# A change to a kernel

A Trainium2 kernel in raw Bass. Each change is traced through the code before it is run; then its result is given, and at the end why.

## The inputs

From the reference program:

~~~python
kernel_name = 'mk_flamingo_gated_d2_seqx_r4_555cb6'
~~~

The reference program's inputs, by name, type and shape:

~~~text
x: float32 [1, 2048, 256]
ctx_768: float32 [1, 1601, 192]
g_xattn: float32 [2]
g_ffn: float32 [2]
L0_xattn_Wq: float32 [256, 256]
L0_xattn_bq: float32 [256]
L0_xattn_Wkv: float32 [512, 192]
L0_xattn_bkv: float32 [512]
L0_xattn_Wo: float32 [256, 256]
L0_xattn_bo: float32 [256]
L0_ffn_gate_w: float32 [8, 256]
L0_ffn_shared_gate: float32 [512, 256]
L0_ffn_shared_up: float32 [512, 256]
L0_ffn_shared_down: float32 [256, 512]
L0_ffn_r_gate: float32 [8, 512, 256]
L0_ffn_r_up: float32 [8, 512, 256]
L0_ffn_r_down: float32 [8, 256, 512]
L1_xattn_Wq: float32 [256, 256]
L1_xattn_bq: float32 [256]
L1_xattn_Wk: float32 [192, 256]
L1_xattn_bk: float32 [256]
L1_xattn_Wv: float32 [192, 256]
L1_xattn_bv: float32 [256]
L1_xattn_W1: float32 [256, 512]
L1_xattn_b1: float32 [512]
L1_xattn_W2: float32 [512, 256]
L1_xattn_b2: float32 [256]
L1_ffn_Wg: float32 [256, 8]
L1_ffn_bg: float32 [8]
L1_ffn_W1: float32 [8, 256, 512]
L1_ffn_b1: float32 [8, 512]
L1_ffn_W2: float32 [8, 512, 256]
L1_ffn_b2: float32 [8, 256]
L1_ffn_gamma: float32 [256]
L1_ffn_beta: float32 [256]
~~~

## The kernel

This version passes the check below. Parts that the changes do not touch are left out, as marked.

~~~python
from contextlib import ExitStack
import concourse.bass as bass
from concourse import mybir
F32 = mybir.dt.float32
BF16 = mybir.dt.bfloat16
I32 = mybir.dt.int32
U32 = mybir.dt.uint32
ALU = mybir.AluOpType
ACT = mybir.ActivationFunctionType
AX = mybir.AxisListType
P = 128
S, D = 2048, 256
M, C = 1601, 192
H, DH = 16, 16
F, E = 512, 8
EPS = 1e-5
SCALE = 1.0 / DH ** 0.5
NT = S // P
KD = D // P
NC = -(-M // P)
MP = NC * P
CH = C // 2
QB = 512
NB = S // QB
TB = QB // P
HG = 4
NG = H // HG
KB = MP // 4
KLAST = M - 3 * KB
VW = 32
# ... lines 31 to 49 left out
        self.mlp = n == 1
# ... lines 51 to 55 left out
def build(nc, a, out):
    ctx = ExitStack()
    with ctx:
# ... lines 59 to 61 left out
        k_img = [nc.dram_tensor(f"k_img{l}", [3, DH, H, MP], BF16).ap() for l in range(2)]
        q_img = [nc.dram_tensor(f"q_img{l}", [3, DH, H, S], BF16).ap() for l in range(2)]
# ... lines 64 to 67 left out
        xn = sb("xn", [P, NT, D])
# ... lines 69 to 94 left out
        w1 = sb("w1", [P, KD, 2 * D])
        b1 = sb("b1", [P, 4])
        w2 = sb("w2", [P, 4, D])
        b2 = sb("b2", [P, 2, D])
        rw = sb("rw", [P, KD, E])
        rb = sb("rb", [P, E])
        stats = sb("stats", [P, 2 * TB, 6])
        mv = sb("mv", [P, 2 * TB, 2])
# ... lines 103 to 106 left out
        rstd = root_bits[:, :].bitcast(F32)
# ... lines 108 to 151 left out
        sums, at = view(work, at, [QB])
        o_norm, at = view(work, at, [2, QB])
        oT, at = view(work, at, [KD, QB])
        hidT, at = view(work, at, [4, QB])
# ... lines 156 to 174 left out
        for L in layers:
# ... lines 176 to 214 left out
        lg = sb("lg", [P, NT, E])
# ... lines 216 to 231 left out
        ps = ctx.enter_context(nc.psum_tensor("ps", [P, 8, 512], F32))
        sems = {}
        def sem(name):
            if name not in sems:
                sems[name] = nc.alloc_semaphore(name)
            return sems[name]
# ... lines 238 to 273 left out
        def norm_sums(out, sq, c):
            for t in range(4):
                for k in range(KD):
                    last = nc.tensor.matmul(out[0:c, t * H:(t + 1) * H], sq[:, k, t * c:(t + 1) * c],
                                            head_rows[:, :], start=(k == 0), stop=(k == KD - 1),
                                            skip_group_check=True)
            return last
        def store_parts(eng, img, parts, cols, rev, done):
            for j in range(3):
                eng.dma_start(img[2 - j if rev else j].rearrange("(k e) h s -> (e h) k s", k=KD)[:, :, cols],
                              parts[j]).then_inc(done, 16)
        def load_k2(eng, l, g, done):
            rows = k_img[l].rearrange("j d h s -> (j d) h s")
            for i, kj, _, n in RUNS:
                eng.dma_start(k2[i * DH:(i + n) * DH, HG * g:HG * g + HG, :],
                              rows[kj * DH:(kj + n) * DH, HG * g:HG * g + HG, :]).then_inc(done, 16)
# ... lines 290 to 293 left out
        vbank = [(3, 0, 1)[c % 3] for c in range(4)] + [(0, 1, 3)[(c - 4) % 3] for c in range(4, NC)]
# ... lines 295 to 299 left out
        def copy_v(c, bank):
            return nc.scalar.activation(v_aug[:, c, :, 0:DH], ps[:, bank, 0:D].rearrange("p (h d) -> p h d", d=DH),
                                        ACT.Copy)
        def pad_v(chain):
            chain(nc.gpsimd.memset(v_aug[:, :, :, DH:VW], 0.0))
            chain(nc.gpsimd.memset(v_aug[:, 0:NC - 1, :, DH:DH + 1], 1.0))
            chain(nc.gpsimd.memset(v_aug[0:M - (NC - 1) * P, NC - 1, :, DH:DH + 1], 1.0))
# ... lines 307 to 323 left out
        def consts_pool(pool):
# ... lines 325 to 334 left out
                           allow_small_or_imprecise_dtypes=True)
            nc.gpsimd.iota(iota_turn[:, :].rearrange("p (k t) -> p k t", t=NT), pattern=[[0, 2], [1, NT]], base=1,
                           channel_multiplier=0,
                           allow_small_or_imprecise_dtypes=True)
            nc.gpsimd.iota(own_row[:, :], pattern=[[P, 2]], base=0, channel_multiplier=1,
                           allow_small_or_imprecise_dtypes=True)
            nc.gpsimd.iota(pad_row[:, :], pattern=[[0, 1]], base=2 * S + 1, channel_multiplier=1,
# ... lines 342 to 351 stand in the diff
                                         ALU.logical_shift_right))
            step(nc.vector.tensor_scalar(root_bits[:, 0:n], half_bits[:, 0:n], -1.0, float(0x5F3759DF), ALU.mult,
                                         ALU.add))
            for _ in range(3):
                step(nc.vector.tensor_tensor(newton[:, 0:n], rstd[:, 0:n], rstd[:, 0:n], ALU.mult))
                step(nc.vector.tensor_tensor(newton[:, 0:n], newton[:, 0:n], var_h[:, 0:n], ALU.mult))
                step(nc.vector.scalar_tensor_tensor(out=rstd[:, 0:n], in0=newton[:, 0:n], scalar=1.5,
                                                    in1=rstd[:, 0:n], op0=ALU.add, op1=ALU.mult))
        def norm_rows(step, src, dst, n=TB):
            for t in range(n):
                last = nc.vector.bn_stats(stats[:, t, :], src(t))
            step(last)
            norm_root(step, n)
            for t in range(n):
                last = nc.vector.tensor_scalar(dst(t), src(t), mv[:, t, 0:1], rstd[:, t:t + 1], ALU.subtract,
                                               ALU.mult)
            return last
        def norm_scales(step, last, n, scale, shift):
            step(last)
            norm_root(step, n)
            nc.vector.tensor_copy(scale, rstd[:, 0:n])
            return nc.vector.scalar_tensor_tensor(out=shift, in0=mv[:, 0:n, 0], scalar=-1.0, in1=rstd[:, 0:n],
                                                  op0=ALU.mult, op1=ALU.mult)
        def layer(L):
            l = L.n
            NTL, T = L.tiles, L.slots
            s_w, s_xn, s_rs, s_m1p = sem(f"attn_weights{l}"), sem(f"xn{l}"), sem(f"rest{l}"), sem(f"mid_parts{l}")
# ... lines 379 to 384 left out
            s_k2, s_q2 = [sem(f"k2_in{l}_{g}") for g in range(NG)], [sem(f"q2_in{l}_{g}") for g in range(NG)]
# ... lines 386 to 392 left out
            def load_q2(eng, at, g, done=None):
                cols = bass.ds(at, QB)
                rows = q_img[l].rearrange("r d h s -> (r d) h s")
                for i, _, qj, n in RUNS:
                    eng.dma_start(q2[i * DH:(i + n) * DH, HG * g:HG * g + HG, :],
                                  rows[qj * DH:(qj + n) * DH, HG * g:HG * g + HG, cols]
                                  ).then_inc(done or s_q2[g], 16)
                eng.dma_start(q2[ROWS:ROWS + SHIFT, HG * g:HG * g + HG, :],
                              shift_dram[l][:, HG * g:HG * g + HG, cols]).then_inc(done or s_q2[g], 16)
            with nc.Block() as block:
                @block.sync
                def _(sp):
                    def store(n):
# ... lines 406 to 408 left out
                        store_parts(sp, (k_img if kind == "k" else q_img)[l],
                                    [part[n % PARTS][j][:, :, 0:w] for j in range(3)],
                                    slice(b * w, (b + 1) * w), kind == "q", s_po[n % PARTS])
                    if l == 0:
# ... lines 413 to 418 left out
                        for i, cols in enumerate([slice(0, 2 * KB), slice(2 * KB, M)]):
                            for k in range(2):
                                sp.dma_start(ctxT[0:CH, k, cols], a["ctxT"][k * CH:(k + 1) * CH, cols]
# ... lines 422 to 434 left out
                    if L.mlp:
                        sp.dma_start(w1[:, :, :], a["w1"].rearrange("(k p) n -> p k n", p=P)).then_inc(s_w, 16)
                        sp.dma_start(b1[:, :], a["b1"]).then_inc(s_w, 16)
                        sp.dma_start(w2[:, :, :], a["w2"].rearrange("(k p) n -> p k n", p=P)).then_inc(s_w, 16)
                    else:
                        sp.dma_start(w2[:, 0:KD, :], a["wo"].rearrange("(k p) n -> p k n", p=P)).then_inc(s_w, 16)
                    for i in range(2):
                        sp.dma_start(b2[:, i, :], spread(a[f"bo{l}"], D)).then_inc(s_w, 16)
                    sp.dma_start(rw[:, :, :], a[f"rw{l}"].rearrange("(k p) n -> p k n", p=P)).then_inc(s_rw, 16)
                    if l == 1:
                        sp.dma_start(rb[:, :], spread(a["rb1"], E)).then_inc(s_rw, 16)
# ... lines 446 to 458 left out
                    sp.wait_ge(s_w, 16 * (5 if L.mlp else 3))
# ... lines 460 to 596 left out
                def _(dve):
# ... lines 598 to 604 left out
                    def item(n):
# ... lines 606 to 620 left out
                        nc.vector.tensor_tensor(part[i][2][:, :, 0:w], rest[:, :, 0:w], part[i][1][:, :, 0:w],
                                                ALU.subtract).then_inc(s_sp, 1)
# ... lines 623 to 670 left out
            with nc.Block() as block:
# ... lines 672 to 674 left out
                def _(sp):
                    with asked(sp):
                        for i in range(PARTS):
                            sp.wait_ge(s_po[i], stored(i, len(items)))
                        for g in range(1, NG):
                            load_k2(sp, l, g, s_ku)
                        sp.wait_ge(s_q2[0], 16 * 4)
                        def load_head(h):
                            for i, _, qj, n in RUNS:
                                sp.dma_start(q_head[i * DH:(i + n) * DH, :],
                                             q_img[l].rearrange("r d h s -> (r d) h s")
                                             [qj * DH:(qj + n) * DH, bass.ds(h, 1), :]
# ... lines 687 to 701 left out
                def _(pe):
                    with asked(pe):
                        keys_in(pe, [0])
                        pe.wait_ge(s_ku, 48 * (NG - 1))
# ... lines 706 to 724 left out
                def _(dve):
                    with asked(dve):
                        def head(h, first):
# ... lines 728 to 738 left out
                            nc.vector.tensor_tensor(max_rest, max_full, max_parts[0], ALU.subtract).then_inc(s_m2, 1)
# ... lines 740 to 742 left out
                            nc.vector.tensor_tensor(max_parts[2], max_rest, max_parts[1], ALU.subtract
                                                    ).then_inc(s_mo, 1)
                        head(0, True)
                        with dve.Fori(1, H) as h:
                            head(h, False)
            s_qk, s_exp, s_pv, s_u = sem(f"scores{l}"), sem(f"exps{l}"), sem(f"pv{l}"), sem(f"pv_copied{l}")
            s_copy, s_inv = sem(f"pv_saved{l}"), sem(f"sums_inverted{l}")
            s_ends, s_img = sem(f"x_normed{l}"), sem(f"rows_in_dram{l}")
# ... lines 751 to 756 stand in the diff
            s_oh, s_cnt, s_tok = sem(f"onehot{l}"), sem(f"counts{l}"), sem(f"tokens_in_tiles{l}")
            s_row, s_list = sem(f"tokens_in_rows{l}"), sem(f"lists{l}")
            s_mx, s_ex, s_xs = sem(f"tops{l}"), sem(f"top_exp{l}"), sem(f"rows_scaled{l}")
            s_sg, s_sa, s_hm, s_sd, s_sy, s_sx = (sem(f"shared_up{l}"), sem(f"shared_act{l}"), sem(f"shared_hidden{l}"),
                                                  sem(f"shared_down{l}"), sem(f"shared_out{l}"), sem(f"shared_added{l}"))
            s_kp, s_kf, s_kh, s_ks, s_kn = (sem(f"k1_projected{l}"), sem(f"k1_full{l}"), sem(f"k1_high{l}"),
# ... lines 763 to 765 left out
            NO = 2 + (4 if L.mlp else 0)
            NU = NO + 3
            GP = 3
            def use(b, k):
                return (b - 1) * NU + k + 1
# ... lines 771 to 780 left out
            with nc.Block() as block:
                @block.tensor
                def _(pe):
                    def scores(b, w):
                        g, c = divmod(w, NC)
# ... lines 786 to 789 left out
                        for half in range(2):
                            u = 2 * w + half
# ... lines 792 to 795 left out
                            for j in range(2):
                                h = HG * g + 2 * half + j
                                for i in range(4):
                                    at = c * P + i * VW
                                    last = nc.tensor.matmul(ps[i * VW:(i + 1) * VW, buf + j, :],
                                                            k2[0:ROWS + SHIFT, h, at:at + VW], q2[0:ROWS + SHIFT, h, :],
                                                            start=True, stop=True, skip_group_check=True)
                            last.then_inc(s_qk, 1)
                    def weigh(b, w):
                        g, c = divmod(w, NC)
                        pe.wait_ge(s_exp, b * STEPS + 2 * w + 2)
                        if c == 0 and not (b == 0 and g < 2):
                            pe.wait_ge(s_u, b * NG + g - 1)
                            if b and g == 1:
                                pe.wait_ge(s_read7, use(b, NO - 1))
                            if b and g == 3:
                                pe.wait_ge(s_read7, use(b, NU - 1))
                        for j in range(HG):
                            last = nc.tensor.matmul(ps[j * VW:(j + 1) * VW, 6 + g % 2, :], v_aug[:, c, HG * g + j, :],
                                                    probs[(b * STEPS + 2 * w + j // 2) % RING][:, j % 2, :],
                                                    start=(c == 0), stop=(c == NC - 1),
                                                    skip_group_check=True)
                        last.then_inc(s_pv, 1)
                    def hidden(b, f, n):
                        if f == 0:
                            for i in range(2):
                                pe.wait_ge(s_oc[i], (b + 1) * 16 * HG * NG // 2)
                        pe.wait_ge(s_read7, n - 1)
                        for k in range(KD):
                            last = nc.tensor.matmul(ps[:, 7, :], w1[:, k, f * P:(f + 1) * P], oT[:, k, :],
                                                    start=(k == 0), stop=(k == KD - 1))
                        last.then_inc(s_full7, 1)
                    def output(b, pair, half, n):
                        if half == 0:
                            for i in range(2):
                                pe.wait_ge(s_oc[i], (b + 1) * 16 * HG * NG // 2)
# ... lines 832 to 837 stand in the diff
                                                    skip_group_check=True)
                        if half == 1:
                            last.then_inc(s_full7, 1)
                    def tail(b, w):
                        k = 4 if L.mlp else 0
                        if L.mlp and 6 <= w < 10:
                            hidden(b - 1, w - 6, use(b, w - 6))
                        elif 10 <= w < 14:
                            pair, half = divmod(w - 10, 2)
                            output(b - 1, pair, half, use(b, k + pair))
                    def turn(b, k, out):
                        for t in range(TB):
                            last = nc.tensor.transpose(out[:, t * P:(t + 1) * P],
                                                       xn[:, b * TB + t, k * P:(k + 1) * P], ident[:, :])
                        return last
                    def logits(b, out):
                        for t in range(TB):
                            for k in range(KD):
                                last = nc.tensor.matmul(out[:, t * E:(t + 1) * E], rxT[l][b][k][:, t * P:(t + 1) * P],
                                                        rw[:, k, :], start=(k == 0), stop=(k == KD - 1),
                                                        skip_group_check=True)
                        return last
                    def route(b, w):
                        if w == 30:
                            pe.wait_ge(s_u, b * NG + 2)
                            pe.wait_ge(s_ends, b)
                            turn(b - 1, 0, ps[:, 7, :]).then_inc(s_full7, 1)
                        elif w == 32:
                            pe.wait_ge(s_read7, use(b, NO))
                            turn(b - 1, 1, ps[:, 7, :]).then_inc(s_full7, 1)
                        elif w == 34:
                            pe.wait_ge(s_read7, use(b, NO + 1))
                            logits(b - 1, ps[:, 7, :]).then_inc(s_full7, 1)
                    pe.wait_ge(s_rw, 16 * (1 + l))
                    for b in range(NB):
                        for w in range(NG * NC):
                            scores(b, w)
                            n = b * NG * NC + w - LAG
                            if n >= 0:
                                weigh(*divmod(n, NG * NC))
                            if b:
                                tail(b, w)
                                route(b, w)
                    for w in range(NG * NC - LAG, NG * NC):
                        weigh(NB - 1, w)
                    def last_turn():
                        pe.wait_ge(s_ends, NB)
                        pe.wait_ge(s_u, NB * NG - 1)
                        for k in range(KD):
                            last = turn(NB - 1, k, ps[:, 5 + k, :])
                        last.then_inc(s_rt, 1)
# ... lines 889 to 913 left out
                    def shared_down(b):
                        if b == 0:
                            pe.wait_ge(s_read7, use(NB, NO - 1))
# ... lines 917 to 926 left out
                    def k_item(n):
                        for ko in range(KD):
                            if n:
                                pe.wait_ge(s_kh, (n - 1) * KD + ko + 1)
                            project_k(1, ko, n, (7, 5)[ko]).then_inc(s_kp, 1)
                    def k_norm(n):
# ... lines 933 to 954 stand in the diff
                        last_logits()
                        counts()
                        lists()
                    else:
                        pe.wait_ge(s_se, 48)
                        for f in range(3):
                            shared_up(0, f)
                        tail(NB, 10)
                        tail(NB, 11)
                        shared_up(0, 3)
                        tail(NB, 12)
                        tail(NB, 13)
# ... lines 967 to 993 left out
                def _(act):
                    for b in range(NB):
                        for u in range(STEPS):
                            w, half = divmod(u, 2)
# ... lines 998 to 1001 left out
                            if half == 0 and b * NG * NC + w >= RING // 2:
                                act.wait_ge(s_pv, b * NG * NC + w - RING // 2 + 1)
                            nc.scalar.activation(probs[(b * STEPS + u) % RING], ps[:, buf:buf + 2, :],
                                                 ACT.Exp, scale=SCALE).then_inc(s_exp, 1)
                    def last_turn():
                        act.wait_ge(s_rt, 1)
# ... lines 1008 to 1066 left out
                def _(dve):
                    tg = tgate[:, l:l + 1]
                    chain = Chain(dve, f"route_chain{l}")
                    def step(_):
                        dve.drain()
                    def group(b, g):
                        n = b * NG + g + 1
                        dve.wait_ge(s_pv, b * NG * NC + NC * (g + 1))
                        nc.vector.tensor_copy(pv_sb, ps[:, 6 + g % 2, :]).then_inc(s_copy, 1)
                        nc.vector.stream_shuffle(out=sums, in_=ps[:, 6 + g % 2, :], mask=[DH] * VW).then_inc(s_u, 1)
                        dve.wait_ge(s_u, n)
                        nc.vector.reciprocal(sums, sums).then_inc(s_inv, 1)
                        dve.wait_ge(s_copy, n)
                        dve.wait_ge(s_inv, n)
                        if g >= 2 or not (b == 0):
# ... lines 1082 to 1101 stand in the diff
                            rows = x[:, now * TB + 2 * pair:now * TB + 2 * pair + 2, :]
                            nc.vector.scalar_tensor_tensor(out=rows, in0=y_tmp.rearrange("p (t d) -> p t d", d=D),
                                                           scalar=tg, in1=rows, op0=ALU.mult,
                                                           op1=ALU.add).then_inc(s_xup[pair], 1)
                            dve.wait_ge(s_xup[pair], now + 1)
                            k += 1
                        if first_group is not None:
                            group(first_group, 0)
                        def tile(tensor):
                            return lambda t: tensor[:, now * TB + t, :]
                        norm_rows(step, tile(x), tile(xn)).then_inc(s_ends, 1)
                    def turned(b):
                        for k in range(KD):
                            dve.wait_ge(s_full7, use(b + 1, NO + k))
                            nc.vector.tensor_copy(rxT[l][b][k], ps[:, 7, :]).then_inc(s_read7, 1)
                    def route(b):
                        ts = range(b * TB, (b + 1) * TB)
                        rows = slice(b * TB, (b + 1) * TB)
                        if b < NB - 1:
                            dve.wait_ge(s_full7, use(b + 1, NO + 2))
                        else:
                            dve.wait_ge(s_lg, 1)
# ... lines 1124 to 1129 stand in the diff
                        if b < NB - 1:
                            last.then_inc(s_read7, 1)
                        step(last)
                        for t in ts:
                            last = nc.vector.max(mx[:, t, :], lg[:, t, :])
                        step(last)
                        for t in ts:
                            last = nc.vector.max_index(ix[:, t, :], mx[:, t, :], lg[:, t, :])
                        step(last)
                        if l == 1:
                            nc.vector.tensor_tensor(wts[:, 2, rows], mx[:, rows, 1], mx[:, rows, 0], ALU.subtract)
                        step(nc.vector.tensor_copy(ixf[:, rows, :], ix[:, rows, :]))
                        for k in range(L.top):
# ... lines 1143 to 1149 left out
                    for b in range(NB):
                        if b == 0:
                            group(b, 0)
                        else:
                            tail(b, b - 1, b)
                        group(b, 1)
                        if b:
# ... lines 1157 to 1163 stand in the diff
                    chain(nc.vector.reciprocal(wts[:, 2, :], wts[:, 1, :]))
                    if l == 1:
                        chain(nc.vector.tensor_tensor(wts[:, 1, :], wts[:, 0, :], wts[:, 2, :], ALU.mult))
                    else:
                        for t in range(NT):
                            last = nc.vector.tensor_scalar(xn[:, t, :], xn[:, t, :], wts[:, 2, t:t + 1], None, ALU.mult)
                        last.then_inc(s_xs, 1)
# ... lines 1171 to 1176 left out
                    while step_ < T:
                        nc.vector.tensor_copy(scan[1 - i][:, 0:step_, :], scan[i][:, 0:step_, :])
                        chain(nc.vector.tensor_tensor(scan[1 - i][:, step_:T, :], scan[i][:, step_:T, :],
                                                      scan[i][:, 0:T - step_, :], ALU.add))
                        i, step_ = 1 - i, 2 * step_
                    incl, other = scan[i], scan[1 - i]
                    chain(nc.vector.tensor_scalar(padi[:, 0, :], incl[:, T - 1, :], float(P - 1), None, ALU.add))
# ... lines 1184 to 1188 left out
                    while step_ < E:
                        nc.vector.tensor_copy(ends[1 - j][:, 0:step_], ends[j][:, 0:step_])
                        chain(nc.vector.tensor_tensor(ends[1 - j][:, step_:E], ends[j][:, step_:E],
                                                      ends[j][:, 0:E - step_], ALU.add))
                        j, step_ = 1 - j, 2 * step_
                    end = ends[j]
                    chain(nc.vector.tensor_tensor(padc[:, 1, :], end[:, :], padc[:, 0, :], ALU.subtract))
                    chain(nc.vector.tensor_tensor(other[:, 0:T, :], incl[:, 0:T, :], tot[:, 0:T, :], ALU.subtract))
                    chain(nc.vector.tensor_tensor(incl[:, 0:T, :], before, other[:, 0:T, :], ALU.add))
                    chain(nc.vector.tensor_tensor(other[:, 0:T, :], incl[:, 0:T, :],
                                                  padc[:, 1, :].unsqueeze(1).broadcast_to([P, T, E]), ALU.add))
                    chain(nc.vector.tensor_tensor(incl[:, 0:T, :], other[:, 0:T, :], oh[:, 0:T, :], ALU.mult))
                    chain(nc.vector.tensor_reduce(slotf[:, 0:T], incl[:, 0:T, :], AX.X, ALU.add))
# ... lines 1202 to 1204 left out
                    chain(nc.vector.tensor_tensor(startf[:, 0:T], slotf[:, 0:T], rankf[:, 0:T], ALU.subtract))
# ... lines 1206 to 1209 left out
                    nc.vector.tensor_tensor(token_in_tile[l][:, :, 0:NTL + 1], in_tile[l],
                                            iota_turn[:, 0:T].unsqueeze(2).broadcast_to([P, T, NTL + 1]), ALU.mult)
                    for k in range(L.top):
                        js = slice(k * NT, (k + 1) * NT)
                        last = nc.vector.tensor_scalar(token_in_tile[l][:, js, NTL + 1:], in_tile[l][:, js, :],
                                                       own_row[:, k:k + 1], None, ALU.mult)
# ... lines 1216 to 1220 left out
                    chain(nc.vector.tensor_reduce(tilef[:, 0:NTL], past, AX.X, ALU.add))
                    nc.vector.tensor_copy(tile_e[:, 0:NTL], tilef[:, 0:NTL])
                    for i in range(PIECES):
                        js = slice(i * T // PIECES, (i + 1) * T // PIECES)
# ... lines 1225 to 1228 left out
                    def places():
# ... lines 1230 to 1232 left out
                        chain(nc.vector.scalar_tensor_tensor(out=code[:, 0:NTL], in0=row, scalar=float(NT),
                                                             in1=pad[:, 0:NTL], op0=ALU.mult, op1=ALU.add))
                        chain(nc.vector.tensor_scalar(pad[:, 0:NTL], code[:, 0:NTL], 0.0, pad_row[:, 0:1],
                                                      ALU.is_equal, ALU.mult))
                        chain(nc.vector.scalar_tensor_tensor(out=dest[:, 0:NTL], in0=code[:, 0:NTL], scalar=-1.0,
                                                             in1=pad[:, 0:NTL], op0=ALU.add, op1=ALU.add))
                        nc.vector.tensor_scalar(fetch[:, 0:NTL], dest[:, 0:NTL], S - 1, None, ALU.bitwise_and)
                    def shared_hidden(b, f):
# ... lines 1241 to 1244 left out
                        nc.vector.tensor_tensor(sh_hT[:, f, :], sh_act[:, n % 2, :], ps[:, 2 * (n % 2) + 1, :], ALU.mult
# ... lines 1246 to 1248 left out
                    else:
                        for b in range(GP, NB):
                            for f in range(4):
                                shared_hidden(b, f)
                            for t in range(TB):
                                n = TB * b + t
                                dve.wait_ge(s_sd, n + 1)
                                nc.vector.scalar_tensor_tensor(out=x[:, n, :], in0=ps[:, (7, 4)[n % 2], 0:D],
                                                               scalar=tgate[:, 2:3], in1=x[:, n, :], op0=ALU.mult,
                                                               op1=ALU.add).then_inc(s_sy, 1)
                        places()
                        for n in range(4):
                            dve.wait_ge(s_kh, KD * (n + 1))
                            nc.vector.tensor_tensor(rest1, full1[n % 2], part1[n % 2][0], ALU.subtract
# ... lines 1263 to 1266 left out
                            nc.vector.tensor_tensor(part1[n % 2][2], rest1, part1[n % 2][1], ALU.subtract
# ... lines 1268 to 1274 left out
                def _(sp):
                    def gather_heads(b, g):
                        later = g == 0 and not (b == 0)
                        sp.wait_ge(s_on, b * NG + g + 1)
                        if later:
                            sp.wait_ge(s_xup[1], b)
                        for j in range(HG):
# ... lines 1282 to 1287 stand in the diff
                            sp.dma_start(dst, src.rearrange("(k p) n -> p k n", p=P)).then_inc(s_se, 16)
                        elif l == 1 and g < 3:
                            for e in ((0, 1, 2), (3, 4, 5), (6, 7))[g]:
                                load_gate(sp, e)
                    for i in range(PARTS):
                        sp.wait_ge(s_po[i], stored(i, len(items)))
                    for g in range(1, NG):
                        load_q2(sp, 0, g)
                        load_k2(sp, l, g, s_k2[g])
                    def store_rows(b):
                        sp.dma_start(xn_img[l].rearrange("(p t) d -> p t d", p=P)[:, b * TB:(b + 1) * TB, :],
                                     xn[:, b * TB:(b + 1) * TB, :]).then_inc(s_img, 16)
                    for b in range(NB):
                        if b:
                            gather_heads(b - 1, NG - 1)
                        for g in range(NG):
                            sp.wait_ge(s_qk, b * STEPS + 2 * NC * (g + 1))
                            if b < NB - 1:
                                load_q2(sp, (b + 1) * QB, g)
                            else:
                                over_group(g)
                            if g < NG - 1:
                                gather_heads(b, g)
# ... lines 1311 to 1317 stand in the diff
                            load_gate(sp, e)
                        for e in range(E):
                            load_up(sp, e)
                        for e in range(DOWN_KEPT):
                            load_down(sp, e)
                        load_wk(sp, 1)
                        load_wv(sp, 1)
                        load_wq(sp, 1)
                        sp.wait_ge(s_xs, 1)
# ... lines 1327 to 1332 left out
                        for n in range(4):
                            sp.wait_ge(s_kl, n + 1)
                            store_parts(sp, k_img[1], part1[n % 2], slice(n * KB, (n + 1) * KB), False, s_kd[n % 2])
                        sp.wait_ge(s_wk[1], 48)
                        sp.wait_ge(s_wv[1], 48)
                        sp.wait_ge(s_wq[1], 48)
                        sp.wait_ge(s_e, 16 * 3 * E)
                    else:
                        for e in range(E):
                            load_down(sp, e)
                            load_biases(sp, e)
# ... lines 1344 to 1350 stand in the diff
                    sp.wait_ge(s_img, 16 * NB)
                @block.gpsimd
                def _(pool):
                    if l == 0:
                        for b in range(GP):
                            for f in range(4):
                                n = 4 * b + f
                                pool.wait_ge(s_sa, n + 1)
                                nc.gpsimd.tensor_tensor(sh_hT[:, f, :], sh_hT[:, f, :], sh_act[:, n % 2, :], ALU.mult
                                                        ).then_inc(s_hm, 1)
                            for t in range(TB):
                                n = TB * b + t
                                pool.wait_ge(s_sy, n + 1)
                                nc.gpsimd.tensor_tensor(x[:, n, :], x[:, n, :], sh_y[:, n % 2, :], ALU.add
# ... lines 1365 to 1378 left out
            with nc.Block() as block:
                @block.sync
                def _(sp):
# ... lines 1382 to 1385 left out
                    for b in range(NB):
                        for k in range(L.top):
# ... lines 1388 to 1402 left out
                def _(pe):
# ... lines 1404 to 1414 left out
                    def up(i):
# ... lines 1416 to 1418 left out
                        for n in range(2 - l):
                            pe.wait_ge((s_wg, s_wu)[n], i + 1)
                            for f in range(4):
                                for k in range(KD):
                                    last = nc.tensor.matmul(ps[:, 2 + 2 * (i % 2) + n, f * P:(f + 1) * P],
                                                            w_now[i % 2][n][:, k, f * P:(f + 1) * P],
                                                            rowsT[i % 2][:, k, :],
                                                            start=(k == 0), stop=(k == KD - 1), skip_group_check=True)
# ... lines 1427 to 1446 left out
                    if l == 0:
                        for c in range(NC):
# ... lines 1449 to 1451 left out
                    else:
# ... lines 1453 to 1459 left out
                        for t in range(NT):
                            if t % TB == 0:
                                pe.wait_ge(s_back[t // TB], 16 * L.top)
# ... lines 1463 to 1507 left out
                def _(dve):
# ... lines 1509 to 1512 left out
                    def hidden(i):
                        if l == 0:
# ... lines 1515 to 1517 left out
                            nc.vector.tensor_tensor(hT[i % 2], act_g[i % 2], ps[:, 3 + 2 * (i % 2), :]
                                                    .rearrange("p (f n) -> p f n", n=P), ALU.mult).then_inc(s_h, 1)
                        else:
# ... lines 1521 to 1524 left out
                            nc.vector.tensor_tensor(act_g[i % 2], ps[:, 2 + 2 * (i % 2), :]
                                                    .rearrange("p (f n) -> p f n", n=P),
                                                    eb1[:, bass.ds(e, 1), :].rearrange("p a f -> p (a f)").unsqueeze(2)
                                                    .broadcast_to([P, 4, P]), ALU.add).then_inc(s_ga, 1)
# ... lines 1529 to 1547 left out
                    tg = tgate[:, 2 + l:3 + l]
                    chain = Chain(dve, f"back_chain{l}")
                    if l == 1:
                        nc.vector.tensor_scalar(gamma, gamma, tg, None, ALU.mult)
                        nc.vector.tensor_scalar(beta, beta, tg, None, ALU.mult).then_inc(s_gb, 1)
# ... lines 1553 to 1597 left out
                def _(pool):
# ... lines 1599 to 1607 left out
                    for i in range(NTL):
# ... lines 1609 to 1616 left out
                        if l == 1 and i < NT:
                            if i == 0:
                                pool.wait_ge(s_gb, 1)
                            nc.gpsimd.tensor_tensor(x[:, i, :], x[:, i, :], beta, ALU.add).then_inc(s_xb, 1)
# ... lines 1621 to 1623 left out
        for L in layers:
# ... lines 1625 to 1662 left out
~~~

## The check

Each version is built for the chip and then run in the instruction-level simulator with its race detector on. The run must end, and the outputs must be finite and agree with the reference within bounds. A version can fail by a data race, a semaphore race, a deadlock, NaN or inf, wrong values, a read of memory that it has not written, or a refusal by the build. The simulator fills memory that was never written with NaN and refuses most reads of bytes that still belong to an earlier tile.

## Change 1, to the kernel above

~~~diff
--- before.py
+++ after.py
@@ -342,10 +342,14 @@
                            allow_small_or_imprecise_dtypes=True)
             nc.gpsimd.iota(iota_tile[:, :], pattern=[[P, 48]], base=0, channel_multiplier=0,
                            allow_small_or_imprecise_dtypes=True)
-        def norm_root(step, n):
+        def norm_means(n):
             for t in range(n):
                 last = nc.vector.bn_aggr(mv[:, t, :], stats[:, t, :])
-            step(last)
+            return last
+        def norm_root(step, n):
+            step(norm_means(n))
+            norm_newton(step, n)
+        def norm_newton(step, n):
             step(nc.vector.tensor_scalar(var_e[:, 0:n], mv[:, 0:n, 1], EPS, None, ALU.add))
             nc.vector.tensor_scalar(var_h[:, 0:n], var_e[:, 0:n], -0.5, None, ALU.mult)
             step(nc.vector.tensor_scalar(half_bits[:, 0:n], var_e[:, 0:n].bitcast(I32), 1, None,
@@ -751,6 +755,7 @@
             s_full7, s_read7 = sem(f"bank7_full{l}"), sem(f"bank7_read{l}")
             s_on, s_oc = sem(f"o_normed{l}"), [sem(f"oT_in{l}_{i}") for i in range(2)]
             s_xup = [sem(f"x_updated{l}_{i}") for i in range(2)]
+            s_oh2 = sem(f"oT_last_half_in{l}")
             s_ln = sem(f"moe_params_in{l}")
             s_e, s_se = sem(f"experts_in{l}"), sem(f"shared_in{l}")
             s_rt, s_rc, s_lg = sem(f"last_rows_turned{l}"), sem(f"last_rows_copied{l}"), sem(f"last_logits{l}")
@@ -832,6 +837,10 @@
                             pe.wait_ge(s_read7, n - 1)
                         src, ks = (hidT, 4) if L.mlp else (oT, KD)
                         t = 2 * pair + half
+                        if b == NB - 1 and half == 0:
+                            pe.wait_ge(s_on, NB * NG + 1)
+                        if b == NB - 1 and t == 2:
+                            pe.wait_ge(s_oh2, 16 * HG)
                         for k in range(ks):
                             last = nc.tensor.matmul(ps[:, 7, half * D:(half + 1) * D], src[:, k, t * P:(t + 1) * P],
                                                     w2[:, k, :], start=(k == 0), stop=(k == ks - 1),
@@ -933,22 +942,29 @@
                         pe.wait_ge(s_ks, KD * (n + 1))
                         norm_sums(ps[:, 3, n * 4 * H:(n + 1) * 4 * H], squares1[n % 2], KC).then_inc(s_kn, 1)
                     def last_projection():
-                        for i in range(2):
-                            pe.wait_ge(s_oc[i], NB * 16 * HG * NG // 2)
-                        pe.wait_ge(s_u, NB * NG)
-                        for f in range(4):
-                            for k in range(KD):
-                                last = nc.tensor.matmul(ps[:, f, :], w1[:, k, f * P:(f + 1) * P], oT[:, k, :],
-                                                        start=(k == 0), stop=(k == KD - 1))
+                        for half in range(2):
+                            cols = slice(half * 2 * P, (half + 1) * 2 * P)
+                            if half:
+                                pe.wait_ge(s_oh2, 16 * HG)
+                            else:
+                                for i in range(2):
+                                    pe.wait_ge(s_oc[i], NB * 16 * HG * NG // 2)
+                                pe.wait_ge(s_on, NB * NG)
+                            for f in range(4):
+                                for k in range(KD):
+                                    last = nc.tensor.matmul(ps[:, f, cols], w1[:, k, f * P:(f + 1) * P], oT[:, k, cols],
+                                                            start=(k == 0), stop=(k == KD - 1), skip_group_check=True)
+                                last.then_inc(s_full7, 1)
+                        for half in range(2):
+                            if half:
+                                pe.wait_ge(s_on, NB * NG + 1)
+                            for f in range(4):
+                                pe.wait_ge(s_read7, use(NB, 4 * half + f))
+                                for t in range(2 * half, 2 * half + 2):
+                                    last = nc.tensor.matmul(ps[:, 4 + t, 0:D],
+                                                            hidT[:, f, t * P:(t + 1) * P], w2[:, f, :],
+                                                            start=(f == 0), stop=(f == 3))
                             last.then_inc(s_full7, 1)
-                        for f in range(4):
-                            pe.wait_ge(s_read7, use(NB, f))
-                            for t in range(TB):
-                                last = nc.tensor.matmul(ps[:, 4 + t, 0:D],
-                                                        hidT[:, f, t * P:(t + 1) * P], w2[:, f, :],
-                                                        start=(f == 0), stop=(f == 3))
-                                if f == 3 and t % 2 == 1:
-                                    last.then_inc(s_full7, 1)
                     if l == 1:
                         last_projection()
                         last_turn()
@@ -1082,20 +1098,63 @@
                             dve.wait_ge(s_oc[g % 2], (b * (NG // 2) + g // 2) * 16 * HG)
                         nc.vector.tensor_tensor(o_norm[:, g % 2, :], pv_sb, sums, ALU.mult).then_inc(s_on, 1)
                         dve.drain()
+                    def last_group():
+                        g, n = NG - 1, NB * NG
+                        dve.wait_ge(s_pv, NB * NG * NC)
+                        nc.vector.stream_shuffle(out=sums, in_=ps[:, 6 + g % 2, :], mask=[DH] * VW).then_inc(s_copy, 1)
+                        dve.wait_ge(s_copy, n)
+                        for i in range(2):
+                            cols = slice(i * 2 * P, (i + 1) * 2 * P)
+                            nc.vector.reciprocal(sums[:, cols], sums[:, cols]).then_inc(s_inv, 1)
+                            if i == 0:
+                                dve.wait_ge(s_oc[g % 2], (NB * NG // 2 - 1) * 16 * HG)
+                            dve.wait_ge(s_inv, n + i)
+                            nc.vector.tensor_tensor(o_norm[:, g % 2, cols], ps[:, 6 + g % 2, cols], sums[:, cols],
+                                                    ALU.mult).then_inc(s_on, 1)
+                        dve.drain()
+                    def own_tail():
+                        last_group()
+                        for half in range(2):
+                            cols = slice(half * 2 * P, (half + 1) * 2 * P)
+                            for f in range(4):
+                                dve.wait_ge(s_full7, use(NB, 4 * half + f))
+                                nc.vector.tensor_scalar(hidT[:, f, cols], ps[:, f, cols], b1[:, f:f + 1], 0.0,
+                                                        ALU.add, ALU.max).then_inc(s_read7, 1)
+                        for pair in range(2):
+                            dve.wait_ge(s_full7, use(NB, 8 + pair))
+                            rows = x[:, (NB - 1) * TB + 2 * pair:(NB - 1) * TB + 2 * pair + 2, :]
+                            nc.vector.scalar_tensor_tensor(out=rows, in0=ps[:, 4 + 2 * pair:6 + 2 * pair, 0:D], scalar=tg,
+                                                           in1=rows, op0=ALU.mult, op1=ALU.add).then_inc(s_xup[pair], 1)
+                            dve.wait_ge(s_xup[pair], NB)
+                            for i in range(2 * pair, 2 * pair + 2):
+                                nc.vector.bn_stats(stats[:, i, :], x[:, (NB - 1) * TB + i, :])
+                        dve.drain()
+                        step(norm_means(TB))
+                        for i in range(TB):
+                            last = nc.vector.tensor_scalar(xn[:, (NB - 1) * TB + i, :], x[:, (NB - 1) * TB + i, :],
+                                                           mv[:, i, 0:1], None, ALU.subtract)
+                        last.then_inc(s_ends, 1)
+                        norm_newton(step, TB)
+                        dve.wait_ge(s_rt, 1)
+                        for i in range(TB):
+                            last = nc.vector.tensor_scalar(xn[:, (NB - 1) * TB + i, :], xn[:, (NB - 1) * TB + i, :],
+                                                           rstd[:, i:i + 1], None, ALU.mult)
+                        last.then_inc(s_xs, 1)
                     def tail(b, now, first_group=None):
-                        group(now, NG - 1)
+                        if b == NB:
+                            last_group()
+                        else:
+                            group(now, NG - 1)
                         k = 0
-                        own = L.mlp and b == NB
                         if L.mlp:
                             for f in range(4):
                                 dve.wait_ge(s_full7, use(b, k))
-                                nc.vector.tensor_scalar(hidT[:, f, :], ps[:, f if own else 7, :], b1[:, f:f + 1], 0.0,
+                                nc.vector.tensor_scalar(hidT[:, f, :], ps[:, 7, :], b1[:, f:f + 1], 0.0,
                                                         ALU.add, ALU.max).then_inc(s_read7, 1)
                                 k += 1
                         for pair in range(2):
                             dve.wait_ge(s_full7, use(b, k))
                             nc.vector.tensor_tensor(y_tmp.rearrange("p (t d) -> p t d", d=D),
-                                                    ps[:, 4 + 2 * pair:6 + 2 * pair, 0:D] if own else
                                                     ps[:, 7, :].rearrange("p (t d) -> p t d", d=D), b2[:, :, :],
                                                     ALU.add).then_inc(s_read7, 1)
                             dve.wait_ge(s_read7, use(b, k))
@@ -1124,6 +1183,11 @@
                         got_logits = ps[:, 7 if b < NB - 1 else 5, 0:TB * E].rearrange("p (t e) -> p t e", e=E)
                         if l == 0:
                             last = nc.vector.tensor_copy(lg[:, rows, :], got_logits)
+                        elif b == NB - 1:
+                            for t in range(TB):
+                                last = nc.vector.scalar_tensor_tensor(out=lg[:, b * TB + t, :], in0=got_logits[:, t, :],
+                                                                      scalar=rstd[:, t:t + 1], in1=rb[:, :],
+                                                                      op0=ALU.mult, op1=ALU.add)
                         else:
                             last = nc.vector.tensor_tensor(lg[:, rows, :], got_logits,
                                                            rb[:, :].unsqueeze(1).broadcast_to([P, TB, E]), ALU.add)
@@ -1157,7 +1221,15 @@
                             turned(b - 1)
                             route(b - 1)
                         group(b, 2)
-                    tail(NB, NB - 1)
+                    if l == 1:
+                        for pair in range(2):
+                            rows = x[:, (NB - 1) * TB + 2 * pair:(NB - 1) * TB + 2 * pair + 2, :]
+                            nc.vector.scalar_tensor_tensor(out=rows, in0=b2[:, :, :], scalar=tg, in1=rows, op0=ALU.mult,
+                                                           op1=ALU.add)
+                        dve.drain()
+                        own_tail()
+                    else:
+                        tail(NB, NB - 1)
                     route(NB - 1)
                     dve.wait_ge(s_ex, 1)
                     chain(nc.vector.tensor_scalar(wts[:, 1, :], wts[:, 0, :], 1.0, None, ALU.add))
@@ -1282,6 +1354,16 @@
                             h = HG * g + j
                             sp.dma_start(oT[(h % 8) * DH:(h % 8 + 1) * DH, h // 8, :],
                                          o_norm[j * VW:j * VW + DH, g % 2, :]).then_inc(s_oc[g % 2], 16)
+                    def gather_last():
+                        g = NG - 1
+                        for i in range(2):
+                            cols = slice(i * 2 * P, (i + 1) * 2 * P)
+                            sp.wait_ge(s_on, NB * NG + i)
+                            for j in range(HG):
+                                h = HG * g + j
+                                sp.dma_start(oT[(h % 8) * DH:(h % 8 + 1) * DH, h // 8, cols],
+                                             o_norm[j * VW:j * VW + DH, g % 2, cols]
+                                             ).then_inc(s_oh2 if i else s_oc[g % 2], 16)
                     def over_group(g):
                         if l == 0 and g < 3:
                             src, dst = a[("sg", "su", "sd")[g]], (g_shared, u_shared, d_shared)[g]
@@ -1311,7 +1393,7 @@
                             if l == 1 and b and g == 1:
                                 sp.wait_ge(s_ends, b)
                                 store_rows(b - 1)
-                    gather_heads(NB - 1, NG - 1)
+                    gather_last()
                     sp.wait_ge(s_pv, NB * NG * NC)
                     if l == 0:
                         for e in range(E):
@@ -1344,7 +1426,7 @@
                         sp.dma_start(eb1[:, :, :].rearrange("p e f -> p (e f)"), a["eb1"]).then_inc(s_e, 16)
                         sp.dma_start(gamma, spread(a["gamma"], D)).then_inc(s_ln, 16)
                         sp.dma_start(beta, spread(a["beta"], D)).then_inc(s_ln, 16)
-                        sp.wait_ge(s_ends, NB)
+                        sp.wait_ge(s_xs, 1)
                         store_rows(NB - 1)
                         sp.wait_ge(s_ln, 32)
                         sp.wait_ge(s_e, 16 * (3 * E + 1))
~~~

### Trace

1. Hunks in order.
   - `norm_root` splits into `norm_means` (`bn_aggr` to `mv`) and `norm_newton`.
   - New semaphore `s_oh2`.
   - `output` gains waits on `s_on` and `s_oh2` for b == NB-1.
   - `last_projection` works in column halves: banks 0 to 3, then banks 4 to 7.
   - DVE gains `last_group` and `own_tail`; `tail` loses `own`.
   - `route` scales the last logits by `rstd` for l == 1.
   - The end of the DVE loop selects `own_tail` for l == 1 and adds `b2` to `x` beforehand.
   - SP gains `gather_last`; the last `store_rows` waits on `s_xs`.

2. `norm_root`: `step(norm_means(n))`, then `norm_newton(step, n)`. The old sequence was `bn_aggr`, step, then the Newton part. For `norm_rows` and `norm_scales` the emitted instructions are identical. Closed.

3. `last_group` counts, with NB = NG = 4 and n = 16. Fifteen earlier groups leave `s_copy`, `s_inv`, `s_on` and `s_u` at 15. The shuffle increments `s_copy` to 16, which meets `dve.wait_ge(s_copy, n)`. The reciprocals raise `s_inv` to 16 and 17, and `dve.wait_ge(s_inv, n + i)` asks 16 and 17. `s_on` ends at 17. The o_norm slot guard is (8 - 1)*64 = 448, the same value that `(b * (NG // 2) + g // 2) * 16 * HG` gives for b=3, g=3. The multiply reads one PSUM operand (bank 7) and one SBUF operand, which is legal on VectorE.

4. Does a wait need `s_u` at 16, which it never reaches now? Printed waits: `group` asks at most 15, `weigh` at most 14, `route` at most 14, and `last_turn` asks `NB * NG - 1` = 15. The wait on 16 in `last_projection` is removed by the diff. Lines 889 to 913 and 917 to 926 are left out and could hold another; no printed line does.

5. `gather_last`: i=0 waits `s_on` 16, moves columns 0:256 and posts 4*16 on `s_oc[1]`, giving 448 + 64 = 512. i=1 waits 17, moves 256:512 and posts 64 on `s_oh2`. The PE waits are 512 on both `s_oc` and `16 * HG` = 64. Each is a full count, so it marks landed data, as the Trainium skill's DMA page requires. While i=0 is being read from `o_norm`, DVE writes only columns 256:512. No overlap of bytes.

6. Layer 0 `output(3, pair, half)`: t=0 waits `s_oc` 512 and `s_on` 17, so DVE has finished reading bank 7 before PE writes it. t=0 and t=1 use oT columns 0:256; t=2 waits `s_oh2`. `s_on` 17 comes from DVE alone and `s_oh2` from SP after it; DVE then waits for `use(4,0)` = 16. No cycle.

7. Layer 1 counts: NO = 6, NU = 9, and both bank-7 semaphores stand at 27 before the end. PE posts `s_full7` 28..31 for half 0, 32..35 for half 1, then 36 and 37. DVE waits `use(NB, 4 * half + f)` = 28..35 and posts the same values on `s_read7`, then waits `use(NB, 8 + pair)` = 36 and 37. PE's second stage waits 28..31, then 32..35. PE issues both first-stage halves without needing DVE's hidT, so there is no cycle. hidT columns t*P for t=0,1 are covered by half 0, and t=2,3 by half 1.

8. Banks of the second stage. Half 0 writes 4 and 5; the last `weigh` waited on every exp (`pe.wait_ge(s_exp, b * STEPS + 2 * w + 2)`), so the score banks are free. Half 1 writes 6 and 7 after `s_on` 17, past both reads of bank 7. DVE reads 4:6 after 36 and 6:8 after 37. Each accumulation group has its own bank, so interleaving over t clears no neighbour's bits.

9. Banks of the first stage. Half 1 writes `ps[:, f, 256:512]`, and its only wait is `s_oh2`. DVE reads `ps[:, f, 0:256]` after `s_full7` 28+f. Does anything order that read before the half-1 write into the same bank? `s_oh2` follows from `s_on` 17, which DVE posts before these reads. So no semaphore orders the two. The bytes are disjoint, but the bank and the quadrants are the same, and the Trainium skill's PSUM page says a TensorE write with a VectorE read at the same instant is a collision even on disjoint columns.

10. How close do they come? Between the end of bank f in half 0 and the first write to bank f in half 1, PE runs the other three banks, six matmuls of 256 columns. At one column per 2.4 GHz cycle that is at least 0.64 µs, and fp32 operands are not faster. The DVE read of 256 PSUM elements costs about (120 + 256)/0.96 = 0.39 µs. DVE normally waits at the semaphore already, since `last_group` ends about when the gather DMAs are still in flight with roughly 2 µs fixed cost. Bank 3 read in half 0 overlaps PE on bank 0 in half 1. No simultaneous access results in ordinary timing. A detector that demands an order per bank would object; one that looks at bytes or at simultaneous access would not.

11. Do half 1's `start=True` clears damage half 0? They clear bits, not data, and half 0's group in that bank is complete. Its last matmul, `k == KD - 1`, comes before the next half begins.

12. x update. `x += tg*b2` comes first over rows of shape [P,2,D], then a drain, then `x += tg*ps`. The sum equals the old x + tg*(y + b2). `s_xup[pair]` reaches 4, meeting `dve.wait_ge(s_xup[pair], NB)` before `bn_stats` reads x. After a drain, `step(norm_means(TB))` drains again before `mv` is read as a scalar.

13. xn and the transposes. DVE writes x - mean and posts `s_ends` = 4. `last_turn` waits `NB` and transposes into banks 5 and 6, whose DVE reads precede `s_ends` in DVE's chain. DVE rescales xn in place only after `dve.wait_ge(s_rt, 1)`, so no transpose still reads it. Reading its own earlier xn write is separated by the drains in `norm_newton`.

14. Values: logits of centred rows times `rstd` plus `rb` equal logits of normalised rows plus `rb`, since `rstd` is per token and so per partition. `rstd[:, 0:4]` stays intact until `route(NB - 1)`, as nothing between rewrites it. `got_logits[:, t, :]` is PSUM and `rb` SBUF, a legal pair.

15. Stored rows: SP waits `s_xs` 1, posted by the last rescale. For l == 1 the other printed `s_xs` increment is under `else` (l == 0), so just one increment exists in layer 1 and the wait cannot be met early.

16. Weighing: counts, data and values close. The riskiest access is PE's half-1 write into banks 0 to 3 beside DVE's half-0 reads, with disjoint columns, no ordering wait and a timing gap of three banks' work. Unseen waits on `s_u` are a smaller risk. The more likely forecast is a pass, with a PSUM bank race as the main alternative.

Verdict before the run: it passes the check (chance of passing: 66 in 100).

### Result

The version failed with a data race.

~~~text
PsumBankConflict: PSUM bank conflict (core 0): PE WRITE(ps) and the earlier DVE READ(ps) both use PSUM bank 0, partitions 0-31, and nothing orders them: the earlier instruction is DVE instruction #891 and engine PE is only synchronized with DVE instructions through #890.
Prior Instruction I-18820 : DVE TensorScalarPtr wait:S[bank7_full1]>=28 out=[dt.float32@work_set+3072:[[5632, 128], [1, 256]]] in=[dt.float32@ps_set:[[4096, 128], [1, 256]], dt.float32@b1_set:[[4, 128], [1, 1]], 0] op0=AluOpType.add reverse0=False op1=AluOpType.max reverse1=False apply_transpose=False is_tensor_scalar_addr=False is_scalar_tensor_tensor=False is_tensor_tensor_scan=False negate_second_output=False  update:S[bank7_read1]++1
Current Instruction I-17262 :  PE Matmult wait:S[oT_last_half_in1]>=64 out=[dt.float32@ps_set+256:[[4096, 128], [1, 256]]] in=[dt.float32@work_set+2304:[[5632, 128], [1, 256]], dt.float32@w1_set:[[1024, 128], [1, 128]]] start_tensor_calc=True stop_tensor_calc=False tile_size=(128, 128) tile_position=(0, 0) 
~~~

## Trying a fix

Step 9 found it: in bank 0, DVE #891 (`bank7_full1` >= 28, 256 columns) is unordered with PE's write at `ps_set+256`, which waits only for `oT_last_half_in1` >= 64. Each half-1 bank needs a wait for its own half-0 read, `s_read7` at 28 to 31.

~~~diff
--- before.py
+++ after.py
@@ -952,4 +952,6 @@
                                 pe.wait_ge(s_on, NB * NG)
                             for f in range(4):
+                                if half:
+                                    pe.wait_ge(s_read7, use(NB, f))
                                 for k in range(KD):
                                     last = nc.tensor.matmul(ps[:, f, cols], w1[:, k, f * P:(f + 1) * P], oT[:, k, cols],
~~~

DVE posts `s_read7` 28 to 31 on its half-0 reads, so each wait orders bank f's read before the half-1 write, banks 1 to 3 included. Those reads need only `s_full7` 28 to 31, which PE posts in half 0, so no cycle arises. No count changes. Banks 4 to 7 are ordered by `s_exp`, `s_on` and `s_ends`. Left-out waits or a later hidden race remain the risk, a modest one. Chance of passing: 88 in 100.

The patched version passed the check.

The pass confirms that `s_read7` at 28 to 31 supplies the missing order, and that no further fault stops the check; the patched version was not run on a chip. The patch cures the fault in all four banks. It gives up PE's freedom to start a half 1 bank before DVE has read its half 0. The second stage's first waits, at the same counts, are now already met. No printed line shows another place to mend.

## Why change 1 failed

The deciding rule is in the Trainium skill's PSUM page: guard by bank and quadrant, not by address. Before the change, `last_projection` filled each bank once, in whole, before DVE was told to read it, and wrote none of the four again. A chip would raise `PSUM_COLLISION` whenever the two accesses overlap; whether they overlap in this kernel was not run.

The trace in hindsight. Step 10 went wrong by weighing time: "No simultaneous access results in ordinary timing". It assumed that a gap of three banks' matmuls could stand in for a semaphore, and that the detector might look at bytes or simultaneity. The printed check names a race detector, and the cited PSUM page requires a semaphore guard by bank. Nothing in `last_projection` waits for `s_read7` until the second stage, after all of the first stage's half 1 writes, which shows the fault before any run.

Step 10's timing was also unsupported: half 1 does follow `s_on` at 17, but after that multiply no semaphore bounds how late DVE makes its half 0 reads against PE. The step also set the cost of one read against the gap, although DVE makes the four reads one after another. Step 16 kept the PSUM race as an alternative, although step 9 had already established that no semaphore orders the pair.

Step 7 was right that PE issues both first-stage halves without needing hidT, but used this only to exclude a cycle; the same fact exposes the conflict.

To carry over. When a change splits a PSUM bank's fill into column halves so that another engine reads one half while TensorE writes the other, look for a wait, direct or through a chain, that orders each half-0 read before the half-1 write of that same bank in the quadrants that both touch. Disjoint columns or an estimated time gap do not supply that order.
